# A change to a kernel

A Trainium2 kernel in raw Bass. Each change is traced through the code before it is run; then its result is given, and at the end why.

## The inputs

From the reference program:

~~~python
kernel_name = 'mk_xattn_ffn_d1_seqx_r2_6a9774'
~~~

The reference program's inputs, by name, type and shape:

~~~text
x: float32 [8, 512, 2048]
ctx_4096: float32 [8, 512, 2048]
L0_ffn_gate: float32 [8, 16]
L0_ffn_kernel: float32 [2048, 2048]
L0_ffn_bias: float32 [2048]
L0_ffn_lora_A: float32 [16, 32, 2048]
L0_ffn_lora_B: float32 [16, 2048, 32]
L0_ffn_lora_A_shared: float32 [32, 2048]
L0_ffn_lora_B_shared: float32 [2048, 32]
~~~

## The kernel

This version passes the check below. Parts that the changes do not touch are left out, as marked.

~~~python
from contextlib import ExitStack
import concourse.bass as bass
import numpy as np
from concourse import mybir
FP32 = mybir.dt.float32
FP16 = mybir.dt.float16
F32R = mybir.dt.float32r
U32 = mybir.dt.uint32
ALU = mybir.AluOpType
ACT = mybir.ActivationFunctionType
AXX = mybir.AxisListType.X
P = 128
B, L, D = 8, 512, 2048
TT = L // P
GC = 512
GPB = D // GC
# ... lines 17 to 20 left out
NT = B * TT
KT = D // P
NL, RANK = 16, 32
# ... lines 24 to 26 left out
TSCALE = 2.0 ** 10
QSCALE = 2.0 ** 9
# ... lines 29 to 50 left out
        return np.ascontiguousarray(a.reshape(2, P, 4, P).transpose(1, 0, 2, 3), dtype=dt)
    high = fwd_w.astype(np.float16).astype(np.float64)
    pair = np.stack([lay(high, np.float16), lay(fwd_w - high, np.float16)], axis=1)
    return lay(fwd, np.float32), pair, np.ascontiguousarray(inv, dtype=np.float32)
def ahead(b, g, k):
    c = (g + k) // GPB
    return (b + c if c else b), (g + k) % GPB
def piece(b, g, h):
    return 2 * GPB * b + 2 * g + h - GPB * B
def later(b, i):
    return not (isinstance(b, int) and b == 0 and i == 0)
def build(nc, x, ctx, gate, w, bias, lora_ab, lora_as, lora_bsT, fwd_tab, inv_tab, eye, nyq_mask, fwd_pair, out):
# ... lines 63 to 70 left out
    with ExitStack() as outer:
        def sb(name, shape, dt=FP32, where=outer):
            return where.enter_context(nc.sbuf_tensor(name, shape, dt))
        def sem(name, where=outer):
            return where.enter_context(nc.semaphore(name))
        ident = sb("ident", [P, P])
        ones = sb("ones", [P, P])
# ... lines 78 to 93 left out
        ps = outer.enter_context(nc.psum_tensor("ps", [P, 8, 512], FP32))
        early_at = -(-nc.sbuf_base // 32) * 32 + 12288
        early = {}
        for name, shape, dt, size in (("w_hi0", [P, KT, 512], FP16, 16384), ("w_lo0", [P, KT, 512], FP16, 16384),
                                      ("xt", [P, 2, D], FP32, 16384), ("h", [P, D], FP32, 8192), ("h16", [P, D // 2], FP16, 2048),
                                      ("b_lo", [P, D], FP16, 4096), ("vl", [P, D], FP32, 8192), ("h_hi0", [P, KT, P], FP16, 4096),
# ... lines 100 to 102 left out
        xt, h, h16, vl = early["xt"], early["h"], early["h16"], early["vl"]
# ... lines 104 to 143 left out
        with ExitStack() as st:
# ... lines 145 to 172 left out
            wtop = sb("wtop", [P, 4], FP32, st)
# ... lines 174 to 198 left out
            top_spec = sem("top_spec", st)
            row_max = sem("row_max", st)
            top_read = sem("top_read", st)
# ... lines 202 to 227 left out
            own = sem("own", st)
# ... lines 229 to 251 left out
            top_ok = sem("top_ok", st)
            topall_ok = sem("topall_ok", st)
# ... lines 254 to 256 left out
            with nc.Block() as block:
                @block.sync
                def _(sp):
# ... lines 260 to 280 left out
                    def store_weights(b, g, h):
# ... lines 282 to 285 left out
                        half_cols = slice(half_w * (D // 2), (half_w + 1) * (D // 2))
                        sp.dma_start(w_pair[0, k, :, half_cols], wch[:, :]).then_inc(s_wst, 16)
                        sp.dma_start(w_pair[1, k, :, half_cols], wcl).then_inc(s_wst, 16)
                    def first_rows_of_x2():
# ... lines 290 to 292 left out
                        sp.dma_start(xt[:, 0, :], x2_g[0, :, 0, :]).then_inc(s_xt[0], 16)
                        sp.dma_start(vl[:, :], ctx[0, L - 1, :].partition_broadcast(P)).then_inc(s_vl, 16)
                        sp.dma_start(xt[:, 1, :], x2_g[0, :, 1, :]).then_inc(s_xt[1], 16)
                    def first_chunk_of_w():
                        for part in range(2):
                            ks = slice(part * KT // 2, (part + 1) * KT // 2)
                            for a, dst in enumerate(("w_hi0", "w_lo0")):
                                sp.dma_start(early[dst][:, ks, :], w_pair[a, ks, :, 0:512].rearrange("k p o -> p k o")).then_inc(s_w[part], 16)
                    def step(b, g, more, lead, far, last, rows, convert):
                        n = GPB * b + g
                        if far:
                            load_row(*ahead(b, g, 3))
                            load_query(*ahead(b, g, 3))
                        if not convert:
                            sp.wait_ge(row_used, n + 1)
                            sp.dma_start(xrow[:, :], w_t[n]).then_inc(s_wx, 16)
                            load_adapter(b, g)
                        elif rows:
                            sp.wait_ge(row_used, n + 1)
                            nb, nt = ahead(b, g, 1)
                            sp.dma_start(xrow[:, :], x_g[nb + 2, :, nt, :]).then_inc(s_xrow, 16)
                        if convert:
                            store_weights(b, g, 0)
                            sp.wait_ge(s_wst, 32 * piece(b, g, 0) + 32)
                            load_weights(b, g, 1)
                            if last and g == GPB - 2:
                                first_rows_of_x2()
                        if not last:
                            load_context(*ahead(b, g, 4))
                        if not convert:
                            sp.wait_ge(wx_used, n + 1)
                            nb, nt = ahead(b, g, 1)
                            sp.dma_start(xrow[:, :], x_g[nb + 2, :, nt, :]).then_inc(s_xrow, 16)
                        if convert:
                            store_weights(b, g, 1)
                            if lead:
                                sp.wait_ge(s_wst, 32 * piece(b, g, 1) + 32)
                                load_weights(*ahead(b, g, 1), 0)
                                if last and g == GPB - 2:
                                    first_chunk_of_w()
                        sp.wait_ge(out_add, 4 * n + 4)
                        sp.dma_start(x2_g[b, :, :, g * GC:(g + 1) * GC], xv[:, :, :]).then_inc(s_st, 16)
                        if lead:
                            sp.wait_ge(s_st, 16 * n + 16)
                            load_residual(*ahead(b, g, 1))
# ... lines 338 to 347 left out
                    sp.dma_start(ident[:, :], eye).then_inc(s_tabs, 16)
# ... lines 349 to 376 left out
                def _(pool):
# ... lines 378 to 432 left out
                    def first_rows(b):
                        rs, nb = ((rsb, nbb), (rsn, nbn))[b]
                        cols = slice(b * TT, (b + 1) * TT)
                        pool.wait_ge(half_ok, 1)
                        pool.wait_ge(var_ok, b + 1)
                        nc.gpsimd.tensor_tensor(rs[:, :], var_eps[:, cols], half[:, :], ALU.pow).then_inc(first_ok, 1)
                        pool.wait_ge(first_ok, 2 * b + 1)
                        nc.gpsimd.tensor_tensor(nb[:, :], negmean[:, cols], rs[:, :], ALU.mult).then_inc(first_ok, 1)
# ... lines 441 to 446 left out
                    def first_of_x2():
                        pool.wait_ge(s_xt[0], 16)
                        pool.wait_ge(s_vl, 16)
                        nc.gpsimd.tensor_tensor(xt[:, 0, :], xt[:, 0, :], vl[:, :], ALU.add).then_inc(vl_ok, 1)
                        pool.wait_ge(ve2_ok, 1)
                        nc.gpsimd.tensor_tensor(rp2[:, :], ve2[:, :], half[:, 0:1], ALU.pow).then_inc(rp_ok, 1)
                    def step(b, g, more, lead, far, rows):
                        if more:
                            fold_q(*ahead(b, g, 2))
                        if lead:
                            corr_sums(*ahead(b, g, 1))
                        out_sums(b, g)
                        if far:
                            subtract_row(*ahead(b, g, 3))
                        if rows and g == GPB - 1:
                            next_rows(b)
                        if more:
                            rest_of_q(*ahead(b, g, 2))
                        if far:
                            rest_of_u(*ahead(b, g, 3))
                    nc.gpsimd.memset(half[:, :], -0.5).then_inc(half_ok, 1)
                    nc.gpsimd.memset(eps1[:, :], EPS * QSCALE ** -2).then_inc(eps_ok, 1)
                    nc.gpsimd.memset(ones[:, :], 1.0).then_inc(eps_ok, 1)
# ... lines 470 to 494 left out
                def _(act):
                    def normalise(b, g):
# ... lines 497 to 505 left out
                        first = isinstance(b, int) and b == 0 and g < 2
                        if first:
# ... lines 508 to 510 left out
                        for t in range(TT):
                            if first:
                                act.wait_ge(s_xs[0][t], 16)
                            src = x_first[t][:, g * GC:(g + 1) * GC] if first else xg[:, k, t, :]
                            nc.scalar.activation(xg[:, k, t, :], src, ACT.Identity,
                                                 bias=nbb[:, t:t + 1], scale=rsb[:, t:t + 1]).then_inc(q_norm, 1)
# ... lines 517 to 523 left out
                    def high_of_u(b, g):
                        m, k = GPB * b + g, g % 2
                        if later(b, g):
                            act.wait_ge(a_spec, 4 * m)
                        for i, h in enumerate((1, 0)):
                            act.wait_ge(u_sub, 2 * m + i + 1)
                            nc.scalar.activation(uh[:, 2 * h:2 * h + 2, :], cg[:, k, 2 * h:2 * h + 2, :], ACT.Copy).then_inc(u_hi, 1)
                    def turn_row(b, g):
                        m = GPB * b + g
                        act.wait_ge(cp_sum, 2 * m + 2)
                        nc.scalar.activation(cp[0:1, EI, :], cp[0:1, EI, :], ACT.Copy, scale=-1.0).then_inc(cp_turn, 1)
                    def store_spectrum(b, g, which):
# ... lines 536 to 544 left out
                        nc.scalar.activation(spe[:, k, which, 1, :], ps[:, even + 1, :], ACT.Copy, scale=nyq[:, 0:1]).then_inc(kept, 1)
# ... lines 546 to 550 left out
                        nc.scalar.activation(spo[:, k, which, :, :], ps[:, odd:odd + 2, :], ACT.Copy, scale=(-1.0, 1.0)[which]).then_inc(kept, 1)
# ... lines 552 to 558 left out
                    def exponentials(b, g):
                        m = GPB * b + g
                        act.wait_ge(max_ok, m + 1)
                        nc.scalar.activation(nmax[:, :], m16[:, :, 0], ACT.Copy, scale=-1.0 / (QSCALE * TSCALE)).then_inc(nmax_ok, 1)
                        act.wait_ge(nmax_ok, m + 1)
                        for j in range(CT):
                            nc.scalar.activation(ps[:, j, :], cr[:, j, :], ACT.Exp, bias=nmax[:, j:j + 1],
                                                 scale=1.0 / (QSCALE * TSCALE)).then_inc(exp_ok, 1)
                    def sums_of_top(b, g):
                        m = GPB * b + g
                        act.wait_ge(top12_ok, m + 1)
                        for j in range(CT):
                            nc.scalar.activation(m12[:, j, :], m16[:, j, 0:TOPK], ACT.Exp, bias=nmax[:, j:j + 1],
                                                 scale=1.0 / (QSCALE * TSCALE), accum_out=zsum[:, j:j + 1]).then_inc(z_ok, 1)
                    def divide_w(b, g):
                        m = GPB * b + g
                        act.wait_ge(rz_ok, m + 1)
                        for j in range(CT):
                            act.wait_ge(exp_ok, 4 * m + j + 1)
                            nc.scalar.activation(ps[:, j, :], ps[:, j, :], ACT.Copy, scale=rz[:, j:j + 1]).then_inc(w_scaled, 1)
                    def transposed_out(b, g):
# ... lines 580 to 582 left out
                        for k in range(4):
                            act.wait_ge(wt_spec, 4 * n + k + 1)
                            nc.scalar.activation(wt[:, 0, k, :], ps[:, k, :], ACT.Copy, scale=WSCALE).then_inc(wt_hi, 1)
                    def weights_high(b, g, h):
# ... lines 587 to 592 left out
                        nc.scalar.activation(wch[:, :], wc[:, :], ACT.Copy, scale=w_scale[:, 0:1]).then_inc(wch_ok, 1)
# ... lines 594 to 597 left out
                    def row_statistics(b, g):
# ... lines 599 to 601 left out
                        act.wait_ge(s_xrow, 16 * n + 16)
                        nc.scalar.activation(xrow[:, :], xrow[:, :], ACT.Copy, accum_out=rsum[:, g:g + 1]).then_inc(row_sum, 1)
                        act.wait_ge(row_sum, n + 1)
                        nc.scalar.activation(nm1[:, g:g + 1], rsum[:, g:g + 1], ACT.Copy, scale=-1.0 / D).then_inc(row_mean, 1)
                        act.wait_ge(row_mean, n + 1)
                        nc.scalar.activation(xrow[:, :], xrow[:, :], ACT.Square, bias=nm1[:, g:g + 1], accum_out=ssq[:, g:g + 1]).then_inc(row_used, 1)
# ... lines 608 to 615 stand in the diff
                            high_of_q(*ahead(b, g, 2))
                        if rows:
                            row_statistics(b, g)
                        if lead:
                            turn_row(*ahead(b, g, 1))
                        if far:
                            normalise(*ahead(b, g, 3))
                        if lead:
                            corr_to_sbuf(*ahead(b, g, 1))
                        if convert:
                            weights_high(b, g, 1)
                        if more:
                            store_spectrum(*ahead(b, g, 2), 1)
                            store_spectrum(*ahead(b, g, 2), 0)
                        if lead:
                            exponentials(*ahead(b, g, 1))
                        if far:
# ... lines 633 to 641 stand in the diff
                    act.wait_ge(tab_lo, 1)
                    nc.scalar.activation(fnl[:, :, :, :], ftl[:, :, OR:OI + 1, :], ACT.Copy, scale=-1.0).then_inc(tab_hi, 1)
                    high_of_u(0, 0)
                    store_spectrum(0, 0, 1)
                    normalise(0, 0)
                    high_of_q(0, 0)
                    store_spectrum(0, 0, 0)
                    normalise(0, 1)
                    high_of_u(0, 1)
                    turn_row(0, 0)
                    high_of_q(0, 1)
                    corr_to_sbuf(0, 0)
                    act.wait_ge(var_ok, 2)
                    store_spectrum(0, 1, 1)
                    store_spectrum(0, 1, 0)
                    exponentials(0, 0)
# ... lines 658 to 666 stand in the diff
                            step(b, g, True, True, True, True, False)
                    for g in range(GPB):
                        step(B // 2, g, True, True, True, True, True)
                    for g in range(GPB):
                        step(B - 3, g, True, True, True, True, True)
                    for g in range(GPB):
# ... lines 673 to 677 left out
                    nc.scalar.activation(h[:, :], xt[:, 0, :], ACT.Identity, bias=nb2[:, 0:1], scale=rs2[:, 0:1]).then_inc(h_ok, 1)
# ... lines 679 to 689 left out
                def _(pe):
# ... lines 691 to 720 left out
                    def q_spectrum(b, g):
                        m, k = GPB * b + g, g % 2
                        pe.wait_ge(q_lo, 2 * m + 2)
                        if later(b, g) and not later(b, g - 1):
                            pe.wait_ge(cprod, 4)
                        for i in range(4):
# ... lines 727 to 750 stand in the diff
                        for i in range(4):
                            forward_pair(4 + i, (OR, OI)[i % 2], (wt[:, 0], wt[:, 1]), i // 2).then_inc(w_spec, 1)
                    def correlation(b, g):
                        m = GPB * b + g
                        pe.wait_ge(cp_turn, m + 1)
                        if not later(b, g):
# ... lines 757 to 766 left out
                    def output(b, g):
                        n = GPB * b + g
                        pe.wait_ge(hi_sum, 2 * n + 2)
                        for t in TURN:
                            pe.wait_ge(op_sum, 6 * n + (4 if t > 1 else 6))
                            for s in range(4):
                                last = nc.tensor.matmul(ps[:, 4 + TURN[t], :], it[:, s, (t % 2) * P:(t % 2 + 1) * P], op[:, t // 2, s, :],
# ... lines 774 to 783 stand in the diff
                            c_spectrum(*ahead(b, g, 2))
                            v_spectrum(*ahead(b, g, 2))
                        output(b, g)
                    pe.wait_ge(tab_hi, 3)
                    pe.wait_ge(tab_lo, 1)
                    c_spectrum(0, 0)
                    v_spectrum(0, 0)
# ... lines 791 to 809 left out
                def _(dve):
# ... lines 811 to 815 left out
                        if later(b, g):
                            dve.wait_ge(exp_ok, 4 * m)
                        nc.vector.tensor_tensor(cr[:, 0:2, :], ps[:, 4:6, :], spe[:, k, 0, 1:3, :], ALU.mult).then_inc(cprod, 1)
                        dve.wait_ge(q_spec, 4 * m + 4)
                        nc.vector.tensor_tensor(eo[:, 2:4, :], ps[:, 6:8, :], spo[:, k, 0, :, :], ALU.mult).then_inc(cprod, 1)
                        nc.vector.tensor_tensor(cr[:, 2:4, :], ps[:, 6:8, :], spo[:, k, 0, ::-1, :], ALU.mult).then_inc(cprod, 1)
                    def weights_rest(b, g, h):
# ... lines 823 to 837 stand in the diff
                        nc.vector.reciprocal(wtop[:, 3:4], wtop[:, 2:3]).then_inc(own, 1)
                        nc.vector.tensor_scalar(w_back[:, :], wtop[:, 2:3], 1.0 / (16384.0 * HSCALE), None, ALU.mult)
                        dve.wait_ge(own, 2)
                        nc.vector.tensor_scalar(w_scale[:, :], wtop[:, 3:4], 16384.0, None, ALU.mult).then_inc(scale_ok, 1)
                    def add_adapter(b, g):
                        n = GPB * b + g
# ... lines 844 to 851 left out
                    def first_statistics(b):
                        dve.sem_clear(own)
                        for t in range(TT):
# ... lines 855 to 857 left out
                            last.then_inc(own, 1)
                        dve.wait_ge(own, TT)
                        for t in range(TT):
                            last = nc.vector.bn_aggr(mv1[:, TT * b + t, :], bn1[:, TT * b + t, :])
                        last.then_inc(own, 1)
                        dve.wait_ge(own, TT + 1)
                        cols = slice(b * TT, (b + 1) * TT)
                        nc.vector.tensor_scalar(negmean[:, cols], mv1[:, cols, 0], -1.0, None, ALU.mult)
                        nc.vector.tensor_scalar(var_eps[:, cols], mv1[:, cols, 1], EPS, QSCALE ** -2, ALU.add, ALU.mult).then_inc(var_ok, 1)
# ... lines 867 to 886 left out
                    def products_odd(b, g, lead):
# ... lines 888 to 892 left out
                        dve.wait_ge(cp_sum, 2 * n + (4 if lead else 2))
# ... lines 894 to 904 left out
                    def top_lags(b, g, convert, adapter):
                        m = GPB * b + g
                        dve.sem_clear(own)
# ... lines 908 to 910 left out
                        nc.vector.tensor_tensor(cr[:, :, 0:HALF], eo[:, :, 0:HALF], eo[:, :, HALF:L], ALU.add).then_inc(own, 1)
                        nc.vector.tensor_tensor(cr[:, :, HALF:L], eo[:, :, 0:HALF], eo[:, :, HALF:L], ALU.subtract).then_inc(own, 1)
                        dve.wait_ge(own, 2)
                        for j in range(CT):
                            nc.vector.max(m16[:, j, 0:8], cr[:, j, :]).then_inc(own, 1)
                        for j in range(CT):
                            dve.wait_ge(own, 6 if j == 0 else j + 3)
                            nc.vector.match_replace(eo[:, j, :], m16[:, j, 0:8], cr[:, j, :], NEG).then_inc(max_ok if j == 0 else own, 1)
                        for i, j in enumerate((1, 2, 3, 0)):
                            dve.wait_ge(own, min(7 + i, 9))
                            nc.vector.max(m16[:, j, 8:16], eo[:, j, :]).then_inc(own, 1)
                        dve.wait_ge(own, 13)
                        nc.vector.memset(m16[:, :, TOPK:16], NEG).then_inc(own, 1)
                        dve.wait_ge(own, 14)
                        for j in range(CT):
                            nc.vector.match_replace(eo[:, j, :], m16[:, j, 8:16], eo[:, j, :], NEG).then_inc(top12_ok if j == 0 else own, 1)
                        if convert:
                            weights_rest(*convert, 1)
# ... lines 929 to 935 left out
                        for j in range(CT):
                            dve.wait_ge(own, max(15, 14 + j))
# ... lines 938 to 947 left out
                    def statistics_of_x2():
                        dve.sem_clear(own2)
                        dve.wait_ge(vl_ok, 1)
                        for c in range(4):
                            last = nc.vector.bn_stats(bn2[:, c, :], xt[:, 0, c * 512:(c + 1) * 512])
# ... lines 953 to 959 left out
                        nc.vector.tensor_scalar(rs2[:, :], rp2[:, :], HSCALE, None, ALU.mult).then_inc(own2, 1)
                        dve.wait_ge(own2, 3)
                        nc.vector.tensor_scalar(nb2[:, :], mv2[:, 0:1], rs2[:, 0:1], -1.0, ALU.mult, ALU.mult).then_inc(nb_ok, 1)
                    def rest_of_x2():
                        for q in range(2):
                            dve.wait_ge(hi_ok, q + 1)
# ... lines 966 to 971 stand in the diff
                            weight_scales()
                        if convert:
                            weights_rest(b, g, 0)
                        if not lead:
                            statistics_of_x2()
                        products_even(b, g)
                        products_odd(b, g, lead)
                        if lead:
                            top_lags(*ahead(b, g, 1), (b, g) if convert else None, None if convert else (b, g))
                        elif convert:
                            weights_rest(b, g, 1)
                            scale_of_x2()
                            rest_of_x2()
                        add_output(b, g)
# ... lines 986 to 997 left out
                    nc.vector.tensor_tensor(cp[:, 0::2, :], eo[:, 0::2, :], eo[:, 1::2, :], ALU.add).then_inc(cp_sum, 1)
                    nc.vector.tensor_tensor(cp[:, 1::2, :], cr[:, 1::2, :], cr[:, 0::2, :], ALU.subtract).then_inc(cp_sum, 1)
                    first_statistics(1)
                    top_lags(0, 0, None, None)
                    for g in range(GPB):
                        step(0, g, True, False)
# ... lines 1004 to 1010 stand in the diff
                        for g in range(GPB):
                            step(b, g, True, True)
                    for g in range(GPB):
                        step(B - 1, g, g + 1 < GPB, True)
        mid.close()
        with ExitStack() as st:
            b_f = sb("b_f", [4 * RANK, D], FP32, st)
            b_hi = sb("b_hi", [4 * RANK, D], FP16, st)
            sb("early", [P, 79872 // 4], FP32, st)
            b_lo = early["b_lo"]
# ... lines 1021 to 1025 left out
            ab = sb("ab", [P, 3, KT * RANK], FP32, st)
            sg = sb("sg", [P, 2, 2, KT * RANK], FP32, st)
# ... lines 1028 to 1032 left out
            a_f = ab[:, 0:2, :].rearrange("p s (k r) -> p s k r", r=RANK)
            a_hi = sb("a_hi", [P, KT, 2, RANK], FP16, st)
            a_lo = sb("a_lo", [P, KT, 2, RANK], FP16, st)
            ax = sb("ax", [P, 2, 2 * RANK], FP32, st)
            axT = sb("axT", [4 * RANK, P], FP16, st)
            brow = sb("brow", [P, D], FP32, st)
            for c in (2, 3):
# ... lines 1040 to 1045 stand in the diff
            s_gt = sem("s_gt", st)
            s_bst = sem("s_bst", st)
            g_ok = sem("g_ok", st)
            mx_ok = sem("mx_ok", st)
            sc_spec = sem("sc_spec", st)
            sc_read = sem("sc_read", st)
            sc_ok = sem("sc_ok", st)
# ... lines 1053 to 1056 left out
            s_out = [sem(f"s_out{k}", st) for k in range(2)]
# ... lines 1058 to 1063 left out
            d_spec = sem("d_spec", st)
            d_ok = sem("d_ok", st)
            y_spec = sem("y_spec", st)
            y_ok = sem("y_ok", st)
            with nc.Block() as block:
                out_t = out.rearrange("b (t p) c -> b p t c", p=P)
                @block.sync
                def _(sp):
                    def load(b, t):
                        sp.dma_start(xt[:, t % 2, :], x2_g[b, :, t, :]).then_inc(s_xt[t % 2], 16)
                    def load_b(b, src):
                        for k in (0, 2 * RANK):
                            sp.dma_start(b_f[k:k + RANK, :].rearrange("r (q c) -> r q c", c=512),
                                         src.rearrange("(q r) c -> r q c", r=RANK)).then_inc(s_ab, 16)
# ... lines 1078 to 1096 left out
                    def load_w(c, part):
                        ks = slice(part * KT // 2, (part + 1) * KT // 2)
                        cols = slice(c * 512, (c + 1) * 512)
                        for a, dst in enumerate((w_hi[c], w_lo[c])):
                            sp.dma_start(dst[:, ks, :], w_pair[a, ks, :, cols].rearrange("k p o -> p k o")).then_inc(s_w[2 * c + part], 16)
# ... lines 1102 to 1105 left out
                    for k in (RANK, 3 * RANK):
                        sp.dma_start(b_f[k:k + RANK, :], lora_bsT).then_inc(s_row, 16)
# ... lines 1108 to 1111 left out
                    load_w(2, 1)
                    sp.dma_start(brow[:, :], bias.partition_broadcast(P)).then_inc(s_brow, 16)
                    load_w(3, 0)
                    load_w(3, 1)
                    sp.wait_ge(s_st, 16 * NG)
                    def step(b, t, more, gated):
# ... lines 1118 to 1125 stand in the diff
                            if t == TT - 2 and not (isinstance(b, int) and b == B - 1):
                                sp.wait_ge(vl_ok, TT * b + TT)
                                load_last(b + 1)
                    for t in range(TT):
                        step(0, t, True, True)
                    with sp.Fori(1, B - 1) as b:
                        for t in range(TT):
                            step(b, t, True, True)
# ... lines 1134 to 1140 stand in the diff
                        n, k = TT * b + t, t % 2
                        pool.wait_ge(s_xt[k], 16 * (2 * b + t // 2 + 1))
                        pool.wait_ge(s_vl, 16 * b + 16)
                        nc.gpsimd.tensor_tensor(xt[:, k, :], xt[:, k, :], vl[:, :], ALU.add).then_inc(vl_ok, 1)
                        pool.wait_ge(ve2_ok, n + 1)
                        nc.gpsimd.tensor_tensor(rp2[:, :], ve2[:, :], half[:, 0:1], ALU.pow).then_inc(rp_ok, 1)
                    def add_bias(b, t):
# ... lines 1148 to 1150 left out
                        nc.gpsimd.tensor_tensor(xt[:, t % 2, :], xt[:, t % 2, :], brow[:, :], ALU.add).then_inc(bias_ok, 1)
# ... lines 1152 to 1162 left out
                def _(act):
                    def normalise(b, t):
# ... lines 1165 to 1170 left out
                        nc.scalar.activation(h[:, :], xt[:, k, :], ACT.Identity, bias=nb2[:, 0:1], scale=rs2[:, 0:1]).then_inc(h_ok, 1)
# ... lines 1172 to 1184 left out
                    def high_of_ax(b, t):
                        n = TT * b + t
                        act.wait_ge(axt_spec, n + 1)
                        if later(b, t):
                            act.wait_ge(d_spec, 4 * n)
                        nc.scalar.activation(axT[:, :], ps[:, 5, 0:P], ACT.Copy).then_inc(axt_hi, 1)
                    def high_of_ab(b):
# ... lines 1192 to 1194 left out
                        nc.scalar.activation(a_hi[:, :, :, :].rearrange("p k s r -> p s k r"), a_f, ACT.Copy,
                                             scale=a_scale[:, 0:1]).then_inc(ab_hi, 1)
                        if later(b, 0):
                            act.wait_ge(d_spec, 4 * TT * b)
                        act.wait_ge(s_ab, 32 * b + 32)
                        nc.scalar.activation(b_hi[:, :], b_f[:, :], ACT.Copy, scale=b_scale[:, 0:1]).then_inc(ab_hi, 1)
                    def step(b, t, more):
                        high_of_ax(b, t)
                        if more:
                            normalise(*ahead(b, t, 1))
                            if t == TT - 1:
                                high_of_ab(b + 1)
                            high_of_h(*ahead(b, t, 1))
# ... lines 1208 to 1218 left out
                def _(pe):
                    def adapter_in(b, t):
# ... lines 1221 to 1224 left out
                        if later(b, t):
                            pe.wait_ge(d_ok, 4 * n)
                        if t == 0:
                            pe.wait_ge(ab_lo, 16 * b + 8)
                        dst = ps[:, 4, 0:2 * RANK]
# ... lines 1230 to 1235 left out
                    def bounds(b, bank, col):
                        pe.wait_ge(mx_ok, b + 1)
                        nc.tensor.matmul(ps[:, bank, col:col + 4], ones[:, :], mx[:, :], start=True, stop=True).then_inc(sc_spec, 1)
                    def transpose_ax(b, t, gated):
# ... lines 1240 to 1242 left out
                        nc.tensor.transpose(ps[:, 5, 0:P], ax[:, :, :].rearrange("p s r -> p (s r)"), ident[:, :]).then_inc(axt_spec, 1)
                    def chunk(b, t, c, gated):
# ... lines 1245 to 1249 left out
                        if later(b, t):
                            pe.wait_ge(y_ok, 4 * n - 3 + c)
                        cols = slice(c * 512, (c + 1) * 512)
# ... lines 1253 to 1259 left out
                                transpose_ax(b, t, gated)
                        last.then_inc(y_spec, 1)
                    def adapter_out(b, t, gated):
                        n = TT * b + t
                        pe.wait_ge(axt_lo, n + 1)
                        if gated and t == TT - 1:
# ... lines 1266 to 1276 stand in the diff
                        adapter_out(b, t, gated)
                        chunk(b, t, 1, gated)
                        chunk(b, t, 2, gated)
                        chunk(b, t, 3, gated)
                        if more:
                            adapter_in(*ahead(b, t, 1))
                    chunk(0, 0, 0, False)
# ... lines 1284 to 1294 left out
                def _(dve):
                    def statistics(b, t):
                        n, k = TT * b + t, t % 2
                        dve.sem_clear(own2)
                        dve.wait_ge(vl_ok, n + 1)
                        for c in range(4):
                            last = nc.vector.bn_stats(bn2[:, c, :], xt[:, k, c * 512:(c + 1) * 512])
# ... lines 1302 to 1317 left out
                    def adapter(b, t):
# ... lines 1319 to 1322 left out
                        nc.vector.tensor_scalar(ax[:, :, :], ps[:, 4, 0:2 * RANK].unsqueeze(1).broadcast_to([P, 2, 2 * RANK]), AXSCALE,
                                                None, ALU.mult).then_inc(ax_ok, 1)
                    def rest_of_ax(b, t):
                        n, rows = TT * b + t, slice(2 * RANK, 4 * RANK)
                        dve.wait_ge(axt_hi, n + 1)
                        nc.vector.tensor_tensor(axT[rows, :], ps[rows, 5, 0:P], axT[rows, :], ALU.subtract).then_inc(axt_lo, 1)
                    def rest_of_ab(b):
# ... lines 1330 to 1335 left out
                        nc.vector.scalar_tensor_tensor(out=b_lo[0:2 * RANK, :], in0=b_f[0:2 * RANK, :], scalar=b_scale[0:2 * RANK, 0:1],
                                                       in1=b_hi[0:2 * RANK, :], op0=ALU.mult, op1=ALU.subtract).then_inc(ab_lo, 8)
                    def add_adapter(b, t):
                        n, k = TT * b + t, t % 2
                        for c in range(4):
                            dve.wait_ge(d_spec, 4 * n + c + 1)
                            cols = slice(c * 512, (c + 1) * 512)
                            nc.vector.scalar_tensor_tensor(out=xt[:, k, cols], in0=ps[:, 4 + c, :], scalar=d_back[:, 0:1],
                                                           in1=xt[:, k, cols], op0=ALU.mult, op1=ALU.add).then_inc(d_ok, 1)
                    def finish(b, t, c):
# ... lines 1346 to 1349 left out
                        if c:
                            dve.wait_ge(d_ok, 4 * n + c + 1)
                        cols = slice(c * 512, (c + 1) * 512)
                        nc.vector.scalar_tensor_tensor(out=xt[:, k, cols], in0=ps[:, c, :], scalar=w_back[:, 0:1], in1=xt[:, k, cols],
                                                       op0=ALU.mult, op1=ALU.add).then_inc(y_ok, 1)
# ... lines 1355 to 1365 left out
                    def gated_part(b, t, part):
                        first = 6 * t + 3 * part
                        for i in range(first, min(first + 3, NL)):
# ... lines 1369 to 1374 left out
                    def scales(b):
                        dve.sem_clear(own3)
# ... lines 1377 to 1382 left out
                        if later(b, 0):
                            dve.wait_ge(d_ok, 4 * TT * b)
# ... lines 1385 to 1389 left out
                    def step(b, t, more, gated):
                        n, nxt = TT * b + t, ahead(b, t, 1)
                        rest_of_ax(b, t)
                        if gated and t == TT - 1:
                            read_bound(b + 1)
                        if more:
                            statistics(*nxt)
                        finish(b, t, 0)
                        dve.wait_ge(y_ok, 4 * n + 1)
                        add_adapter(b, t)
                        if gated and t == TT - 1:
                            scales(b + 1)
                            rest_of_ab(b + 1)
                        finish(b, t, 1)
                        if more:
                            rest_of_h(*nxt)
                        if gated and t < TT - 1:
                            gated_part(b, t, 0)
                        finish(b, t, 2)
                        if gated and t < TT - 1:
                            gated_part(b, t, 1)
                            if t == TT - 2:
                                dve.wait_ge(g_ok, NL * b + NL)
                                largest(b + 1)
                        finish(b, t, 3)
                        if more:
# ... lines 1416 to 1421 stand in the diff
                    nc.vector.tensor_reduce(mx[RANK:2 * RANK, 3:4], b_f[RANK:2 * RANK, :], AXX, ALU.max, apply_absolute_value=True)
                    dve.wait_ge(s_first, 16)
                    largest(0)
                    read_bound(0)
                    scales(0)
                    rest_of_ab(0)
# ... lines 1428 to 1435 left out
def kernel(x, ctx_4096, L0_ffn_gate, L0_ffn_kernel, L0_ffn_bias, L0_ffn_lora_A, L0_ffn_lora_B,
# ... lines 1437 to 1440 left out
    nyq_mask = np.ones((P, 1), np.float32)
    nyq_mask[0] = 0.0
    arrays = {
# ... lines 1444 to 1448 left out
        "lora_ab": np.concatenate([
            np.asarray(L0_ffn_lora_A).reshape(NL, RANK, KT, P).transpose(0, 3, 2, 1).reshape(NL, P, KT * RANK),
            np.asarray(L0_ffn_lora_B).reshape(NL, 4, 512, RANK).transpose(0, 1, 3, 2).reshape(NL, P, 512)], axis=2),
        "lora_as": np.ascontiguousarray(np.asarray(L0_ffn_lora_A_shared).reshape(RANK, KT, P).transpose(2, 1, 0).reshape(P, KT * RANK)),
# ... lines 1453 to 1465 left out
~~~

## The check

Each version is built for the chip and then run in the instruction-level simulator with its race detector on. The run must end, and the outputs must be finite and agree with the reference within bounds. A version can fail by a data race, a semaphore race, a deadlock, NaN or inf, wrong values, a read of memory that it has not written, or a refusal by the build. The simulator fills memory that was never written with NaN and refuses most reads of bytes that still belong to an earlier tile. The race detector takes semaphore waits and drains, with what follows from them, as order. Queue order serves between TensorE's matmuls and transposes, except in the row-tile case below; on another engine it does not order a compute instruction's write after an earlier compute instruction's read, whatever the distance. It also counts as data races, when nothing orders them, two engines on one PSUM bank and 32-partition quadrant, reads included; two matmuls from different row tiles of one tiling mode into one bank and quadrant; and two Pool instructions in which different Q7 cores both read or both write the same 16 partitions, the cores being counted from each operand's start partition. A wait on an engine's compute instruction covers its earlier compute instructions. Most reads of SBUF or PSUM bytes last written under another tensor's name are refused, padding included.

## Change 1, to the kernel above

~~~diff
--- before.py
+++ after.py
@@ -608,8 +608,10 @@
                         if g == GPB - 1:
                             act.wait_ge(row_used, n + 1)
                             nc.scalar.activation(ve1[:, :], ssq[:, :], ACT.Identity, bias=eps1[:, 0:1], scale=QSCALE ** -2 / D).then_inc(ve_ok, 1)
-                    def step(b, g, more, lead, far, rows, convert):
+                    def step(b, g, more, lead, far, rows, convert, first=False):
                         transposed_out(b, g)
+                        if first:
+                            high_of_u(0, 2)
                         if convert:
                             weights_high(b, g, 0)
                         if more:
@@ -633,9 +635,10 @@
                             high_of_u(*ahead(b, g, 3))
                         if lead:
                             sums_of_top(*ahead(b, g, 1))
-                            divide_w(*ahead(b, g, 1))
                         if not convert:
                             sum_of_weights(b, g)
+                        if lead:
+                            divide_w(*ahead(b, g, 1))
                     act.wait_ge(s_ft, 32)
                     nc.scalar.activation(fth[:, :, :, :], ft[:, :, :, :], ACT.Copy).then_inc(tab_hi, 1)
                     nc.scalar.activation(fnh[:, :, :, :], ft[:, :, OR:OI + 1, :], ACT.Copy, scale=-1.0).then_inc(tab_hi, 1)
@@ -658,9 +661,9 @@
                     sums_of_top(0, 0)
                     divide_w(0, 0)
                     normalise(0, 2)
-                    high_of_u(0, 2)
                     act.wait_ge(eps_ok, 2)
-                    for g in range(GPB):
+                    step(0, 0, True, True, True, True, False, True)
+                    for g in range(1, GPB):
                         step(0, g, True, True, True, True, False)
                     with act.Fori(1, B // 2) as b:
                         for g in range(GPB):
@@ -727,24 +730,29 @@
                             if later(b, g) and later(b, g - 1):
                                 pe.wait_ge(out_add, 4 * m - 7 + i)
                             forward_pair(4 + i, i, (qh, ql[k]), i // 2).then_inc(q_spec, 1)
-                    def transpose_w(b, g, scale):
+                    def transpose_w(b, g):
                         n = GPB * b + g
                         pe.wait_ge(w_ready, 4 * n + 4)
-                        if scale:
-                            pe.wait_ge(top_ok, 1)
-                            nc.tensor.transpose(ps[0:1, 3, 0:P], wtop[:, 0:1], ident[:, :]).then_inc(top_spec, 1)
                         for k in range(4):
-                            if scale and k == 3:
-                                pe.wait_ge(row_max, 1)
-                                nc.tensor.matmul(ps[:, 3, P:P + 1], ones[0:1, :], wtop[0:1, 1:2], start=True, stop=True).then_inc(topall_ok, 1)
-                                pe.wait_ge(top_read, 1)
                             for j in range(CT):
                                 last = nc.tensor.transpose(ps[:, k, j * P:(j + 1) * P], wd[:, j, k * P:(k + 1) * P], ident[:, :])
                             last.then_inc(wt_spec, 1)
-                    def weight_spectra(b, g, lead):
+                    def top_to_row():
+                        pe.wait_ge(top_ok, 1)
+                        nc.tensor.transpose(ps[0:1, 3, 0:P], wtop[:, 0:1], ident[:, :]).then_inc(top_spec, 1)
+                    def top_to_all():
+                        pe.wait_ge(row_max, 1)
+                        nc.tensor.matmul(ps[:, 3, P:P + 1], ones[0:1, :], wtop[0:1, 1:2], start=True, stop=True).then_inc(topall_ok, 1)
+                    def weight_spectra(b, g, lead, scale):
                         n = GPB * b + g
                         pe.wait_ge(wt_lo, 4 * n + 4)
+                        if scale:
+                            top_to_row()
                         for i in range(4):
+                            if scale and i == 1:
+                                top_to_all()
+                            if scale and i == 3:
+                                pe.wait_ge(top_read, 1)
                             forward_pair(i, (ER, EI)[i % 2], (wt[:, 0], wt[:, 1]), i // 2).then_inc(w_spec, 1)
                         if lead:
                             pe.wait_ge(cprod, 4 * n + 8)
@@ -774,10 +782,10 @@
                                                         start=(s == 0), stop=(s == 3))
                             last.then_inc(out_spec, 1)
                     def step(b, g, more, lead, scale=False):
-                        transpose_w(b, g, scale)
+                        transpose_w(b, g)
                         if lead:
                             q_spectrum(*ahead(b, g, 1))
-                        weight_spectra(b, g, lead)
+                        weight_spectra(b, g, lead, scale)
                         if lead:
                             correlation(*ahead(b, g, 1))
                         if more:
@@ -823,15 +831,16 @@
                         dve.wait_ge(wch_ok, piece(b, g, h) + 1)
                         nc.vector.scalar_tensor_tensor(out=wcl, in0=wc[:, :], scalar=w_scale[:, 0:1], in1=wch[:, :],
                                                        op0=ALU.mult, op1=ALU.subtract).then_inc(wcl_ok, 1)
-                    def largest_weight():
+                    def largest_of_rows():
                         dve.wait_ge(wx_used, KT)
                         nc.vector.tensor_reduce(wtop[:, 0:1], wsum[:, :], AXX, ALU.max).then_inc(top_ok, 1)
+                    def largest_of_row():
                         dve.wait_ge(top_spec, 1)
                         nc.vector.tensor_reduce(wtop[0:1, 1:2], ps[0:1, 3, 0:P], AXX, ALU.max).then_inc(row_max, 1)
+                    def weight_scales():
+                        dve.sem_clear(own)
                         dve.wait_ge(topall_ok, 1)
                         nc.vector.tensor_scalar(wtop[:, 2:3], ps[:, 3, P:P + 1], 1e-30, None, ALU.max).then_inc(top_read, 1)
-                    def weight_scales():
-                        dve.sem_clear(own)
                         dve.wait_ge(top_read, 1)
                         nc.vector.tensor_scalar(wtop[:, 2:3].bitcast(U32), wtop[:, 2:3].bitcast(U32), 0x7F800000, None, ALU.bitwise_and).then_inc(own, 1)
                         dve.wait_ge(own, 1)
@@ -966,6 +975,8 @@
                             nc.vector.tensor_tensor(h_rest[q], h[:, q * D // 2:(q + 1) * D // 2], h16[:, :], ALU.subtract).then_inc(lo_ok, 1)
                     def step(b, g, lead, convert, first=False):
                         w_rest(b, g)
+                        if first:
+                            largest_of_row()
                         if lead:
                             corr_products(*ahead(b, g, 1))
                         if first:
@@ -1004,7 +1015,7 @@
                     with dve.Fori(1, B // 2) as b:
                         for g in range(GPB):
                             step(b, g, True, False)
-                    largest_weight()
+                    largest_of_rows()
                     for g in range(GPB):
                         step(B // 2, g, True, True, g == 0)
                     with dve.Fori(B // 2 + 1, B - 1) as b:
@@ -1040,6 +1051,7 @@
                 w_hi.append(sb(f"w_hi{c}", [P, KT, 512], FP16, st))
                 w_lo.append(sb(f"w_lo{c}", [P, KT, 512], FP16, st))
             s_row = sem("s_row", st)
+            b_zero = sem("b_zero", st)
             s_brow = sem("s_brow", st)
             s_ab = sem("s_ab", st)
             s_sg = [sem(f"s_sg{k}", st) for k in range(2)]
@@ -1118,8 +1130,14 @@
                         n = TT * b + t
                         if gated and t < TT - 1:
                             load_adapters(b, t)
-                        sp.wait_ge(y_ok, 4 * n + 4)
-                        sp.dma_start(out_t[b, :, t, :], xt[:, t % 2, :]).then_inc(s_out[t % 2], 16)
+                        if not more and t == TT - 1:
+                            for c in range(4):
+                                cols = slice(c * 512, (c + 1) * 512)
+                                sp.wait_ge(y_ok, 4 * n + c + 1)
+                                sp.dma_start(out_t[b, :, t, cols], xt[:, t % 2, cols]).then_inc(s_out[t % 2], 16)
+                        else:
+                            sp.wait_ge(y_ok, 4 * n + 4)
+                            sp.dma_start(out_t[b, :, t, :], xt[:, t % 2, :]).then_inc(s_out[t % 2], 16)
                         if more:
                             sp.wait_ge(s_out[t % 2], 16 * (2 * b + t // 2 + 1))
                             load(*ahead(b, t, 2))
@@ -1134,7 +1152,7 @@
                     for t in range(TT):
                         step(B - 1, t, t + 2 < TT, False)
                     for k in range(2):
-                        sp.wait_ge(s_out[k], 16 * NT // 2)
+                        sp.wait_ge(s_out[k], 16 * (NT // 2 + 3 * k))
                 @block.gpsimd
                 def _(pool):
                     def add_last(b, t):
@@ -1266,11 +1284,12 @@
                             pe.wait_ge(sc_read, b + 2)
                         if t == 0:
                             pe.wait_ge(ab_lo, 16 * b + 16)
+                        if not later(b, t):
+                            pe.wait_ge(b_zero, 1)
                         for c in range(4):
-                            nc.tensor.matmul(ps[:, 4 + c, :], axT[:, :], b_hi[:, c * 512:(c + 1) * 512], start=True, stop=False)
-                        for c in range(4):
-                            nc.tensor.matmul(ps[:, 4 + c, :], axT[0:2 * RANK, :], b_lo[0:2 * RANK, c * 512:(c + 1) * 512],
-                                             start=False, stop=True).then_inc(d_spec, 1)
+                            cols = slice(c * 512, (c + 1) * 512)
+                            nc.tensor.matmul(ps[:, 4 + c, :], axT[:, :], b_hi[:, cols], start=True, stop=False)
+                            nc.tensor.matmul(ps[:, 4 + c, :], axT[:, :], b_lo[:, cols], start=False, stop=True).then_inc(d_spec, 1)
                     def step(b, t, more, gated):
                         if later(b, t):
                             chunk(b, t, 0, gated)
@@ -1416,6 +1435,7 @@
                             adapter(*nxt)
                     dve.sem_clear(own3)
                     nc.vector.memset(mx[:, 3:4], 0.0).then_inc(own3, 1)
+                    nc.vector.memset(b_lo[2 * RANK:4 * RANK, :], 0.0).then_inc(b_zero, 1)
                     dve.wait_ge(s_row, 48)
                     nc.vector.tensor_reduce(mx[:, 1:2], ab[:, 1, :], AXX, ALU.max, apply_absolute_value=True)
                     dve.wait_ge(own3, 1)
~~~

### Trace

1. The hunks, in order.
- a. ACT `step` gains `first`; `high_of_u(0, 2)` moves behind `transposed_out(0, 0)` (`uh`, `cg`, `u_hi`, `a_spec`).
- b. ACT: `divide_w` moves behind `sum_of_weights` (banks 0 to 3, `w_scaled`, `rz_ok`).
- c. ACT prologue: `high_of_u(0, 2)` leaves; step (0, 0) is peeled.
- d. PE: the transpose into `ps[0:1, 3, 0:P]` and the matmul into `ps[:, 3, P:P + 1]` move from `transpose_w` to `weight_spectra` (`top_ok`, `top_spec`, `row_max`, `topall_ok`, `top_read`).
- e. PE `step` passes `scale` on.
- f. DVE: `largest_weight` splits in three.
- g. DVE: `largest_of_row` follows `w_rest`; `largest_of_rows` precedes step (4, 0).
- h. New semaphore `b_zero`.
- i. SP: the last store becomes four column stores; the final `s_out` waits change.
- j. PE `adapter_out`: `b_zero` wait, matmuls interleaved per bank, the second on 128 rows.
- k. DVE: memset of `b_lo[64:128]`.

2. Hunks a, c: counts. `high_of_u` was called for m = 0, 1, 2, then m = 3 in step (0, 0) through `ahead(b, g, 3)`. The order stays 0, 1, 2, 3, so `u_hi` counts 2 per m as before. Its waits travel with it: `a_spec` >= 8, `u_sub` >= 5, 6.
Can the later position close a cycle? `transposed_out(0, 0)` waits on `wt_spec` 1 to 4, from `transpose_w(0, 0)`, the first call of PE step (0, 0), which waits on `w_ready` >= 4. A reader of m = 2 is `c_spectrum(*ahead(0, 0, 2))`, late in that same PE step. `transposed_out` therefore does not depend on `u_hi` for m = 2. The write of `uh` is held behind earlier spectra by `a_spec`.

3. Hunk b: `sum_of_weights(b, g)` now precedes `divide_w(next)`. Its body is left out. It belongs to the `xrow` chain: SP waits `row_used` >= n + 1, loads `w_t[n]`, later waits `wx_used` >= n + 1. `row_statistics(b, g)` stands earlier in the same ACT step, so the load can be issued. SP's `load_row` and `load_query` before it serve group n + 3; their waits are left out. `divide_w` keeps `rz_ok` and `exp_ok`. Does DVE stall on `wx_used` while owing `rz_ok`? The one printed DVE wait is `dve.wait_ge(wx_used, KT)` with KT = 16, met at n = 15 by step (3, 3), and now met earlier. `divide_w(4, 0)` needs `rz_ok` >= 17 from `top_lags` in DVE step (3, 3), before that wait.

4. Hunks d, f, g at n = 16: writes to bank 3. PE runs `transpose_w` (bank 3 at k = 3), `q_spectrum` (banks 4 to 7), then `pe.wait_ge(wt_lo, 68)`, then `top_to_row`. Who read bank 3 before? ACT `transposed_out` reads `ps[:, 3, :]`. DVE `w_rest(4, 0)` has its body left out; `wt_lo` by position is its increment, four per group. The passing code wrote bank 3 with `forward_pair(3, ...)` behind only this `wt_lo` wait, and `top_to_row` stands behind the same wait, so `pe.wait_ge(wt_lo, 4 * n + 4)` is the line that frees the bank for both.

5. The handshake. DVE: `largest_of_rows` gives `top_ok` = 1 before step (4, 0). `w_rest` gives `wt_lo` 68. `largest_of_row` waits `top_spec` >= 1, which PE gives right after the `wt_lo` wait. DVE reads `ps[0:1, 3, 0:128]` while PE runs `forward_pair(0)` into bank 0: different banks. `top_to_all` waits `row_max` >= 1, so the read of bank 3 quadrant 0 has finished before the matmul writes column 128, and `wtop[0:1, 1:2]` is written. The Trainium skill, "PSUM — Partial Sum Buffer", warns that disjoint columns of one bank and quadrant still collide; the `row_max` wait covers that case.

6. DVE then runs `corr_products(4, 1)`, waiting on `q_spec` up to 72 and `exp_ok` >= 68. `q_spectrum(4, 1)` precedes `weight_spectra` on PE; `exponentials(4, 0)` is in ACT step (3, 3). Both are met. `weight_scales` waits `topall_ok` and reads `ps[:, 3, 128:129]`, while PE writes banks 1 and 2. At i = 3 PE waits `top_read` >= 1 before overwriting bank 3. DVE reaches `top_read` without needing `w_spec`, since `products_even` comes later. No cycle forms. The `start=True` matmul clears only bank 3 bits, and no group is open there.

7. `dve.sem_clear(own)` now stands before the `topall_ok` wait. Between it and the previous use of `own` lie the same instructions apart from reordering; `largest_of_row` and `corr_products` increment `row_max` and `cprod`, not `own`. The first later increment of `own` follows `dve.wait_ge(top_read, 1)`. The write of `wtop[:, 2:3]` is read behind that wait too. Removed PE waits: all three reappear once each.

8. Hunk k: who used `b_lo[64:128]` earlier? `b_lo` is `early["b_lo"]`, placed at a fixed address. The printed writer is `rest_of_ab`, rows 0:64 only. The printed first-block code does not name `b_lo`; `h_rest` is defined in lines left out. The memset is in the second block, at its DVE prologue. It is an fp16 SBUF write starting at partition 64, 64 partitions, legal for VectorE. It overlaps no rows of `rest_of_ab`. It is written under the name `b_lo` before the first read: `pe.wait_ge(b_zero, 1)` at (0, 0). Later trips follow on the PE queue. The `then_inc(own3, 1)` memset before it and the wait on `own3` are untouched.

9. Hunk j: values. `axT` rows 0:64 hold the high part; rows 64:128 hold the finite remainder from `rest_of_ax`, covered by `axt_lo`. Rows 64:128 times zero add nothing, so the sum equals the earlier 64-row product. Each bank 4 + c gets `start=True` then `start=False`, both K = 128, one row tile. `d_spec` still rises once per bank, after that bank's last matmul, so `add_adapter` reads bank 4 + c while PE writes 5 + c. Bank 5 is now overwritten only after c = 0, behind `axt_lo`, which follows both readers of the transposed `ax`. ACT rewrites `axT` after `d_spec` >= 4n, and DVE after `axt_hi`.

10. Hunk i. Only (7, 3) has `not more and t == 3`; step (7, 2) has `more` false but t = 2. n = 31, k = 1. `y_ok` rises once per `finish(c)` in order, so waits 125 to 128 match columns c. Each store reads columns that `finish(c)` completed; that call follows `d_ok` for c, and later calls touch other columns. Could 125 be met early? Only DVE increments `y_ok`. `s_out[0]`: 16 stores, 256 = 16 * 16. `s_out[1]`: 15 + 4 = 19 stores, 304 = 16 * (16 + 3). The four are in flight together, but only the full total is awaited; the last partial wait on `s_out[1]` is 240 at (7, 1), before they are issued.

11. Weighing. No printed line yields a race, a cycle or a changed value, and one added semaphore is small growth. The riskiest new access is `top_to_row` writing bank 3, closed by `pe.wait_ge(wt_lo, 4 * n + 4)`, next the 128-row read of `b_lo`, closed by `b_zero`. Left-out bodies (`sum_of_weights`, `w_rest`) remain unverified. The version should pass.

Verdict before the run: it passes the check (chance of passing: 77 in 100).

### Result

The version failed with a data race.

~~~text
RaceCondition: Single-core race (core 0)
WRITE(xt_51) without proper synchronization with prior op READ(xt_51) that updates s_out1 to 256, but this WRITE only waited on s_out1 >= 240. The prior op is SDMA packets on HWDGE queue of SP (qSPDynamicHW) engines 0,1,2,3,4,5,6,7,8,9,10,11,12,13,14,15 (#574 on engine 0).
Prior Instruction I-13279 :  SP DMACopy wait:S[y_ok]>=125 out=[dt.float32@out_set+8126464:[[2048, 128], [1, 512]]] in=[dt.float32@xt_51_set+2048:[[4096, 128], [1, 512]]] queue=qSPDynamicHW mode=Copy oob_is_err=True cce_op=AluOpType.bypass single_packet=False ant_dge_precooked=True  update:S[s_out1]+=16
Current Instruction I-23372 : DVE TensorScalarPtr wait:S[d_spec]>=125 out=[dt.float32@xt_51_set+2048:[[4096, 128], [1, 512]]] in=[dt.float32@ps_set+2048:[[4096, 128], [1, 512]], dt.float32@d_back_set:[[1, 128], [1, 1]], dt.float32@xt_51_set+2048:[[4096, 128], [1, 512]]] op0=AluOpType.mult reverse0=False op1=AluOpType.add reverse1=False apply_transpose=False is_tensor_scalar_addr=False is_scalar_tensor_tensor=True is_tensor_tensor_scan=False negate_second_output=False  update:S[d_ok]++1
~~~

## Trying a fix

SP's store I-13279 waits `y_ok` >= 125 and reads columns 0 to 511 of `xt[:, 1, :]`. DVE's I-23372, waiting `d_spec` >= 125, writes those columns and raises `d_ok`; it is `add_adapter(7, 3)` at c = 0. With n = 31, `finish(7, 3, 0)` raises `y_ok` to 125, and DVE `step` calls `add_adapter` only afterwards. Column block 0 is therefore final at `d_ok` = 125. DVE has only `s_out1` >= 240 behind it, while the store brings 256. The new column wait `4 * n + c + 1` set this off; the old wait for 128 covered all four updates. For c = 1 to 3, `finish` waits on `d_ok` first and writes last. Column 0 needs `d_ok` >= 125. Waiting for `y_ok` >= 126 would also order it, but would tie the store to column 1.

~~~diff
--- before.py
+++ after.py
@@ -1134,5 +1134,5 @@
                             for c in range(4):
                                 cols = slice(c * 512, (c + 1) * 512)
-                                sp.wait_ge(y_ok, 4 * n + c + 1)
+                                sp.wait_ge(d_ok if c == 0 else y_ok, 4 * n + c + 1)
                                 sp.dma_start(out_t[b, :, t, cols], xt[:, t % 2, cols]).then_inc(s_out[t % 2], 16)
                         else:
~~~

`add_adapter` at c = 0 waits `y_ok` >= 125 before it writes, so `d_ok` >= 125 puts both DVE updates of column 0 before its store. The other three stores keep their waits of 126 to 128. DVE waits for none of these stores, so no cycle forms, and the `s_out` totals stay 256 and 304. Later `d_ok` increments follow the counted one on DVE. The main remaining risk is a wrong value that the race kept from being compared. Chance of passing: 94 in 100.

The patched version passed the check.

The run confirms the `d_ok` wait for column block 0; the other three stores keep `y_ok` waits of 126 to 128. The patch cures the fault: the four column stores and their overlap with the later `finish` calls stay, and no order beyond the needed one is added. No other printed place needs mending. The other hunks passed only together, which proves none alone, and the patched version was not run on a chip.

## Why change 1 failed

The rule comes from the code: a piece may be stored only after its last writer. Column block 0 is final at the first `d_ok` update of `add_adapter`, because DVE `step` calls `add_adapter(b, t)` after `finish(b, t, 0)`. For the other blocks `finish` waits on `d_ok` (`if c:`) and writes last. Before the change, `sp.wait_ge(y_ok, 4 * n + 4)` protected the store.

A chip is exposed too: the store can carry out columns 0 to 511 without the adapter term, depending on timing (not run).

The trace in hindsight. Step 10 went wrong: "Each store reads columns that `finish(c)` completed; that call follows `d_ok` for c, and later calls touch other columns." It took `finish` for the last writer of every column block, without walking the DVE `step`.

For c = 0 this is false on both sides of the semicolon: `finish(0)` did not complete its columns, it does not follow `d_ok` 125, and a later call, `add_adapter`, touches the same columns. The printed code shows it: the guard `if c:` in `finish`, and the call `add_adapter(b, t)` after `finish(b, t, 0)`. Listing the writers of `xt[:, 1, 0:512]` in program order would have shown the race.

The counts in step 10 (125 to 128, 240, 256, 304) hold, and the patched version keeps them except that 125 is now awaited on `d_ok`. Step 11 inherits the error: "No printed line yields a race" is false, and the riskiest new access was this store, not `top_to_row`. The trace named no fault at all.

To carry over. When one store behind a final count is split into pieces released by partial counts, list every writer of each piece in the producer's program order and check that the partial count follows the last one. Read conditional waits such as `if c:` for the index they skip.
